# Phase 1 start-up reworked: staged first load, statistics run-ahead over the first twelve steps, and late preparation of the output weights

A Trainium2 kernel in Tile, reviewed for correctness before it was run.

## The reference

~~~python
import numpy as np
import jax
import jax.numpy as jnp
def _softmax(x, axis=-1):
    return jax.nn.softmax(x, axis=axis)
def _gelu(x):
    return jax.nn.gelu(x, approximate=True)
def _silu(x):
    return jax.nn.silu(x)
def _sigmoid(x):
    return jax.nn.sigmoid(x)
def _layernorm(x, axis=-1, eps=1e-5):
    m = jnp.mean(x, axis=axis, keepdims=True)
    v = jnp.var(x, axis=axis, keepdims=True)
    return (x - m) / jnp.sqrt(v + eps)
def _scatter_add(tgt, idx, src, axis=0):
    return tgt.at[idx].add(src)
def _segment_sum(src, seg, n):
    return jax.ops.segment_sum(src, seg, n)
kernel_name = 'mk_conv_seq_d2_conv_nhwc128_bca9bd'
def setup_inputs(seed: int = 0):
    np.random.seed(seed)
    _w = jnp.asarray
    def _rec_inputs():
        import jax
        import jax.numpy as jnp
        _gk = jax.random.key(seed)
        x = -0.0003482 + 1 * jax.random.normal(jax.random.fold_in(_gk, 1), (1, 384, 384, 128), jnp.float32)
        return x
    x = _rec_inputs()
    def _L0_conv_setup():
        import jax, jax.numpy as jnp
        import numpy as np
        EPS = 1e-05
        def _layernorm(x, g, b):
            mu = jnp.mean(x, axis=-1, keepdims=True)
            var = jnp.var(x, axis=-1, keepdims=True)
            return (x - mu) * jax.lax.rsqrt(var + EPS) * g + b
        def _linear(x, W, b):
            return jnp.einsum('...i,oi->...o', x, W) + b
        key = jax.random.key(seed)
        ks = jax.random.split(key, 16)
        B, L, D = (1, 384, 128)
        s = 1.0 / np.sqrt(D)
        inp = {'z': jax.random.normal(ks[0], (B, L, L, D), dtype=jnp.float32), 'norm_g': jnp.ones((D,), jnp.float32), 'norm_b': jnp.zeros((D,), jnp.float32), 'Wa': jax.random.uniform(ks[1], (D, D), jnp.float32, -s, s), 'ba': jax.random.uniform(ks[2], (D,), jnp.float32, -s, s), 'Wb': jax.random.uniform(ks[3], (D, D), jnp.float32, -s, s), 'bb': jax.random.uniform(ks[4], (D,), jnp.float32, -s, s), 'Wga': jax.random.uniform(ks[5], (D, D), jnp.float32, -s, s), 'bga': jax.random.uniform(ks[6], (D,), jnp.float32, -s, s), 'Wgb': jax.random.uniform(ks[7], (D, D), jnp.float32, -s, s), 'bgb': jax.random.uniform(ks[8], (D,), jnp.float32, -s, s), 'Wo': jax.random.uniform(ks[9], (D, D), jnp.float32, -s, s), 'bo': jax.random.uniform(ks[10], (D,), jnp.float32, -s, s), 'Wgo': jax.random.uniform(ks[11], (D, D), jnp.float32, -s, s), 'bgo': jax.random.uniform(ks[12], (D,), jnp.float32, -s, s), 'normo_g': jnp.ones((D,), jnp.float32), 'normo_b': jnp.zeros((D,), jnp.float32)}
        return inp
    _L0_conv_all = _L0_conv_setup()
    _L0_conv_in = {k: v for k, v in _L0_conv_all.items() if k in ('norm_g', 'norm_b', 'Wa', 'ba', 'Wb', 'bb', 'Wga', 'bga', 'Wgb', 'bgb', 'Wo', 'bo', 'Wgo', 'bgo', 'normo_g', 'normo_b', )}
    del _L0_conv_all
    def _L1_conv_setup():
        import jax, jax.numpy as jnp
        import numpy as np
        LN_EPS = 1e-05
        def _layer_norm(x, scale, bias):
            mu = jnp.mean(x, axis=-1, keepdims=True)
            var = jnp.mean(jnp.square(x - mu), axis=-1, keepdims=True)
            return (x - mu) * jax.lax.rsqrt(var + LN_EPS) * scale + bias
        key = jax.random.key(seed)
        ks = jax.random.split(key, 8)
        B, N, C, H = (1, 384, 128, 128)
        s_in = 1.0 / np.sqrt(C)
        s_h = 1.0 / np.sqrt(H)
        return {'pair': jax.random.normal(ks[0], (B, N, N, C), jnp.float32), 'W_left': jax.random.normal(ks[1], (C, H), jnp.float32) * s_in, 'b_left': jnp.zeros((H,), jnp.float32), 'W_right': jax.random.normal(ks[2], (C, H), jnp.float32) * s_in, 'b_right': jnp.zeros((H,), jnp.float32), 'W_gate': jax.random.normal(ks[3], (C, H), jnp.float32) * s_in, 'b_gate': jnp.zeros((H,), jnp.float32), 'W_eq': jax.random.normal(ks[4], (C, H), jnp.float32) * s_in, 'b_eq': jnp.zeros((H,), jnp.float32), 'W_out': jax.random.normal(ks[5], (H, C), jnp.float32) * s_h, 'b_out': jnp.zeros((C,), jnp.float32), 'ln_scale': jnp.ones((C,), jnp.float32), 'ln_bias': jnp.zeros((C,), jnp.float32)}
    _L1_conv_all = _L1_conv_setup()
    _L1_conv_in = {k: v for k, v in _L1_conv_all.items() if k in ('W_left', 'b_left', 'W_right', 'b_right', 'W_gate', 'b_gate', 'W_eq', 'b_eq', 'W_out', 'b_out', 'ln_scale', 'ln_bias', )}
    del _L1_conv_all
    return {
        "x": x,
        "L0_conv_norm_g": _L0_conv_in["norm_g"],
        "L0_conv_norm_b": _L0_conv_in["norm_b"],
        "L0_conv_Wa": _L0_conv_in["Wa"],
        "L0_conv_ba": _L0_conv_in["ba"],
        "L0_conv_Wb": _L0_conv_in["Wb"],
        "L0_conv_bb": _L0_conv_in["bb"],
        "L0_conv_Wga": _L0_conv_in["Wga"],
        "L0_conv_bga": _L0_conv_in["bga"],
        "L0_conv_Wgb": _L0_conv_in["Wgb"],
        "L0_conv_bgb": _L0_conv_in["bgb"],
        "L0_conv_Wo": _L0_conv_in["Wo"],
        "L0_conv_bo": _L0_conv_in["bo"],
        "L0_conv_Wgo": _L0_conv_in["Wgo"],
        "L0_conv_bgo": _L0_conv_in["bgo"],
        "L0_conv_normo_g": _L0_conv_in["normo_g"],
        "L0_conv_normo_b": _L0_conv_in["normo_b"],
        "L1_conv_W_left": _L1_conv_in["W_left"],
        "L1_conv_b_left": _L1_conv_in["b_left"],
        "L1_conv_W_right": _L1_conv_in["W_right"],
        "L1_conv_b_right": _L1_conv_in["b_right"],
        "L1_conv_W_gate": _L1_conv_in["W_gate"],
        "L1_conv_b_gate": _L1_conv_in["b_gate"],
        "L1_conv_W_eq": _L1_conv_in["W_eq"],
        "L1_conv_b_eq": _L1_conv_in["b_eq"],
        "L1_conv_W_out": _L1_conv_in["W_out"],
        "L1_conv_b_out": _L1_conv_in["b_out"],
        "L1_conv_ln_scale": _L1_conv_in["ln_scale"],
        "L1_conv_ln_bias": _L1_conv_in["ln_bias"],
    }
def reference(x, L0_conv_norm_g, L0_conv_norm_b, L0_conv_Wa, L0_conv_ba, L0_conv_Wb, L0_conv_bb, L0_conv_Wga, L0_conv_bga, L0_conv_Wgb, L0_conv_bgb, L0_conv_Wo, L0_conv_bo, L0_conv_Wgo, L0_conv_bgo, L0_conv_normo_g, L0_conv_normo_b, L1_conv_W_left, L1_conv_b_left, L1_conv_W_right, L1_conv_b_right, L1_conv_W_gate, L1_conv_b_gate, L1_conv_W_eq, L1_conv_b_eq, L1_conv_W_out, L1_conv_b_out, L1_conv_ln_scale, L1_conv_ln_bias):
    import jax
    import jax.numpy as jnp
    def _L0_conv_ref(z, norm_g, norm_b, Wa, ba, Wb, bb, Wga, bga, Wgb, bgb, Wo, bo, Wgo, bgo, normo_g, normo_b):
        import jax, jax.numpy as jnp
        import numpy as np
        EPS = 1e-05
        def _layernorm(x, g, b):
            mu = jnp.mean(x, axis=-1, keepdims=True)
            var = jnp.var(x, axis=-1, keepdims=True)
            return (x - mu) * jax.lax.rsqrt(var + EPS) * g + b
        def _linear(x, W, b):
            return jnp.einsum('...i,oi->...o', x, W) + b
        z_n = _layernorm(z, norm_g, norm_b)
        a = _linear(z_n, Wa, ba) * jax.nn.sigmoid(_linear(z_n, Wga, bga))
        b = _linear(z_n, Wb, bb) * jax.nn.sigmoid(_linear(z_n, Wgb, bgb))
        x = jnp.einsum('bijd,bjkd->bikd', a, b)
        x = _layernorm(x, normo_g, normo_b)
        return z + _linear(x, Wo, bo) * jax.nn.sigmoid(_linear(z_n, Wgo, bgo))
    def _L1_conv_ref(pair, W_left, b_left, W_right, b_right, W_gate, b_gate, W_eq, b_eq, W_out, b_out, ln_scale, ln_bias):
        import jax, jax.numpy as jnp
        import numpy as np
        LN_EPS = 1e-05
        def _layer_norm(x, scale, bias):
            mu = jnp.mean(x, axis=-1, keepdims=True)
            var = jnp.mean(jnp.square(x - mu), axis=-1, keepdims=True)
            return (x - mu) * jax.lax.rsqrt(var + LN_EPS) * scale + bias
        left = pair @ W_left + b_left
        right = pair @ W_right + b_right
        gate = jax.nn.sigmoid(pair @ W_gate + b_gate)
        left = left + (pair @ W_eq + b_eq)
        right_sum = jnp.sum(right, axis=2, keepdims=True)
        out = left * right_sum
        out = out * gate
        out = out @ W_out + b_out
        return _layer_norm(out + pair, ln_scale, ln_bias)
    def _gn(v, G=32, eps=1e-5):
        B_, H_, W_, C_ = v.shape
        g = v.reshape(B_, H_, W_, G, C_ // G)
        m = jnp.mean(g, axis=(1, 2, 4), keepdims=True)
        s = jnp.var(g, axis=(1, 2, 4), keepdims=True)
        return ((g - m) / jnp.sqrt(s + eps)).reshape(v.shape)
    def _ln_c(v, eps=1e-6):
        m = jnp.mean(v, axis=-1, keepdims=True)
        s = jnp.var(v, axis=-1, keepdims=True)
        return (v - m) / jnp.sqrt(s + eps)
    def _ln_t(v, eps=1e-5):
        m = jnp.mean(v, axis=-1, keepdims=True)
        s = jnp.var(v, axis=-1, keepdims=True)
        return (v - m) / jnp.sqrt(s + eps)
    def _to_tokens(v):
        B_, H_, W_, C_ = v.shape
        return v.reshape(B_, H_ * W_, C_)
    def _from_tokens(t, like):
        return t.reshape(like.shape)
    x = _L0_conv_ref(x, L0_conv_norm_g, L0_conv_norm_b, L0_conv_Wa, L0_conv_ba, L0_conv_Wb, L0_conv_bb, L0_conv_Wga, L0_conv_bga, L0_conv_Wgb, L0_conv_bgb, L0_conv_Wo, L0_conv_bo, L0_conv_Wgo, L0_conv_bgo, L0_conv_normo_g, L0_conv_normo_b)
    x = _L1_conv_ref(x, L1_conv_W_left, L1_conv_b_left, L1_conv_W_right, L1_conv_b_right, L1_conv_W_gate, L1_conv_b_gate, L1_conv_W_eq, L1_conv_b_eq, L1_conv_W_out, L1_conv_b_out, L1_conv_ln_scale, L1_conv_ln_bias)
    return x
_drawn_inputs = setup_inputs
def setup_inputs(seed=0):
    import zlib
    import numpy as np
    out = dict(_drawn_inputs(seed))
    spreads = {'L0_conv_norm_g': (1.0, 0.2),
     'L0_conv_norm_b': (0.0, 0.1),
     'L0_conv_normo_g': (1.0, 0.2),
     'L0_conv_normo_b': (0.0, 0.1),
     'L1_conv_b_left': (0.0, 0.1),
     'L1_conv_b_right': (0.0, 0.1),
     'L1_conv_b_gate': (0.0, 0.1),
     'L1_conv_b_eq': (0.0, 0.1),
     'L1_conv_b_out': (0.0, 2.0),
     'L1_conv_ln_scale': (1.0, 0.2),
     'L1_conv_ln_bias': (0.0, 0.1)}
    factors = {'L0_conv_bga': 3.422, 'L0_conv_bgb': 3.918, 'L0_conv_bgo': 4.098}
    for name, (base, spread) in spreads.items():
        noise = np.random.default_rng([zlib.crc32(name.encode()), seed]).standard_normal(out[name].shape)
        drawn = base * np.exp(spread * noise) if base else spread * noise
        out[name] = jnp.asarray(drawn.astype(out[name].dtype))
    for name, factor in factors.items():
        out[name] = (out[name] * factor).astype(out[name].dtype)
    return out
~~~

## The kernel before

This version passed the check below.

~~~python
from contextlib import ExitStack
import concourse.bass as bass
import concourse.tile as tile
from concourse import mybir
from concourse.masks import make_identity
from concourse._compat import with_exitstack
FP = mybir.dt.float32
AF = mybir.ActivationFunctionType
ALU = mybir.AluOpType
AX = mybir.AxisListType
PSUM = bass.MemoryType.PSUM
DRAM = bass.MemoryType.DRAM
EPS = 1e-5
@with_exitstack
def kernel_body(ctx: ExitStack, tc: tile.TileContext, ins, out: bass.AP):
    nc = tc.nc
    ctx.enter_context(tc.manual_schedule())
    P = 128
    x = ins["x"][0]
    N, C = x.shape[1], x.shape[2]
    NB = N // P
    y_out = out[0]
    const = ctx.enter_context(tc.tile_pool(name="const", bufs=1))
    dram = ctx.enter_context(tc.tile_pool(name="dram", bufs=1, space=DRAM))
    A = dram.tile([P, N, N], FP, tag="A", name="A")
    B = dram.tile([P, N, N], FP, tag="B", name="B")
    G = dram.tile([N, N, C], FP, tag="G", name="G")
    Z = dram.tile([N, N, C], FP, tag="Z", name="Z")
    X = [dram.tile([P, P, N], FP, tag=f"X{q}", name=f"X{q}") for q in range(NB)]
    def ctile(shape, name):
        return const.tile(shape, FP, tag=name, name=name)
    ident = ctile([P, P], "ident")
    make_identity(nc, ident)
    center = ctile([P, P], "center")
    mhalf = ctile([P, 16], "mhalf")
    nc.gpsimd.memset(mhalf, -0.5)
    def column(name, q=None):
        t = ctile([P, 1], "c_" + name)
        (q or nc.sync).dma_start(out=t, in_=ins[name].rearrange("(c o) -> c o", o=1))
        return t
    def rows(name, q=None):
        t = ctile([P, C], "r_" + name)
        (q or nc.sync).dma_start(out=t, in_=ins[name].partition_broadcast(P))
        return t
    def matrix(name):
        t = ctile([P, P], "m_" + name)
        nc.sync.dma_start(out=t, in_=ins[name])
        return t
    L0, L1 = "L0_conv_", "L1_conv_"
    wT, bcol = {}, {}
    w_o0 = ctile([P, P], "w_o0")
    nb_w, ob_w = ctile([P, P], "nb_w"), ctile([P, P], "ob_w")
    def over(t, n):
        return t[:, None, :].to_broadcast([P, n, C])
    CG, CX, CT, BR = 64, 16, 4, 32
    TS = CX // CT
    NT = NB * (N // CX)
    with tc.tile_pool(name="wprep", bufs=6) as wp, tc.tile_pool(name="p1x", bufs=4) as px, tc.tile_pool(name="p1s", bufs=3) as ps, tc.tile_pool(
        name="p1o", bufs=2
    ) as po, tc.tile_pool(name="p1t", bufs=2, space=PSUM) as ppt, tc.tile_pool(
        name="p1p", bufs=6, space=PSUM
    ) as ppp:
        tiles, turned, bts, gated, b_out_of = {}, {}, {}, {}, []
        def place(n):
            rb, c = divmod(n, N // CX)
            return rb * P, c * CX
        def fetch(n, parts=1):
            if n >= NT:
                return
            r0, c0 = place(n)
            xt = px.tile([P, CX, C], FP, tag="xt", name=f"xt_{n}")
            for k in range(0, CX, CX // parts):
                nc.sync.dma_start(
                    out=xt[:, k : k + CX // parts, :], in_=x[r0 : r0 + P, c0 + k : c0 + k + CX // parts, :]
                )
            tiles[n] = {
                "x": xt,
                "st": ps.tile([P, CX, 6], FP, tag="st", name=f"st_{n}"),
                "mv": ps.tile([P, CX, 2], FP, tag="mv", name=f"mv_{n}"),
                "rstd": ps.tile([P, CX], FP, tag="rstd", name=f"rstd_{n}"),
                "off": ps.tile([P, CX], FP, tag="off", name=f"off_{n}"),
            }
        def statistics(n, t):
            if n >= NT:
                return
            for c in range(t * CT, (t + 1) * CT):
                nc.vector.bn_stats(tiles[n]["st"][:, c, :], tiles[n]["x"][:, c, :])
                nc.vector.bn_aggr(tiles[n]["mv"][:, c, :], tiles[n]["st"][:, c, :])
        def norm_factors(n, c0=0, c1=CX):
            if n >= NT:
                return
            mv, rstd, off = (tiles[n][k][:, c0:c1] for k in ("mv", "rstd", "off"))
            nc.gpsimd.tensor_scalar(rstd, mv[:, :, 1], EPS, None, ALU.add)
            nc.gpsimd.tensor_tensor(rstd, rstd, mhalf[:, 0 : c1 - c0], ALU.pow)
            nc.gpsimd.tensor_tensor(off, mv[:, :, 0], rstd, ALU.mult)
            nc.gpsimd.tensor_scalar(off, off, -1.0, None, ALU.mult)
            if c0 == 0:
                tiles[n]["zn"] = px.tile([P, CX, C], FP, tag="zn", name=f"zn_{n}", bufs=2)
        def normalise(n, t, cs=range(CT)):
            if n >= NT:
                return
            g = tiles[n]
            for c in (t * CT + k for k in cs):
                nc.scalar.activation(
                    g["zn"][:, c, :], g["x"][:, c, :], AF.Identity,
                    bias=g["off"][:, c : c + 1], scale=g["rstd"][:, c : c + 1],
                )
        def residual(n):
            if n >= NT:
                return
            r0, c0 = place(n)
            zb = po.tile([P, CX, C], FP, tag="zb", name=f"zb_{n}")
            nc.gpsimd.tensor_tensor(zb, tiles[n]["x"], over(b_out, CX), ALU.add)
            nc.gpsimd.dma_start(out=Z[r0 : r0 + P, c0 : c0 + CX, :], in_=zb)
        def turn(s):
            n, t = divmod(s, TS)
            if n >= NT:
                return
            ptr = ppt.tile([P, CT, P], FP, tag="ptr", name=f"ptr_{s}")
            for c in range(CT):
                nc.tensor.transpose(ptr[:, c, :], tiles[n]["zn"][:, t * CT + c, :], ident)
            turned[s] = ptr
        def turned_out(s):
            if s // TS >= NT:
                return
            zT = ps.tile([P, CT, P], FP, tag="zT", name=f"zT_{s}")
            nc.scalar.copy(zT, turned[s])
            turned[s] = zT
        def gate(s):
            n, t = divmod(s, TS)
            gs = gated.pop(s)
            gt = tiles[n]["gt"]
            nc.scalar.activation(gt[:, t * CT : (t + 1) * CT, :], gs, AF.Sigmoid)
            if t == TS - 1:
                r0, c0 = place(n)
                nc.gpsimd.dma_start(out=G[r0 : r0 + P, c0 : c0 + CX, :], in_=gt)
                tiles.pop(n - 1, None)
        def step(s):
            n, t = divmod(s, TS)
            r0, c0 = place(n)
            if t == 0:
                fetch(n + 3)
                if n:
                    norm_factors(n + 1)
                tiles[n]["at"] = po.tile([P, CX, P], FP, tag="at", name=f"at_{n}")
                tiles[n]["gt"] = po.tile([P, CX, C], FP, tag="gt", name=f"gt_{n}")
                if c0 % CG == 0:
                    bts[n // (CG // CX)] = po.tile([P, P, CG], FP, tag="bt", name=f"bt_{n}")
            at, bt = tiles[n]["at"], bts[n // (CG // CX)]
            k0 = c0 % CG + t * CT
            zT = turned.pop(s)
            ahead = (n + 1, t - 1) if t else (n, TS - 1)
            def proj(k):
                pk = ppp.tile([P, CT, P], FP, tag="pk", name=f"p{k}_{s}")
                nc.tensor.matmul(pk, lhsT=wT[k], rhs=zT, start=True, stop=True)
                return pk
            def sigmoid(k, pg):
                sg = ps.tile([P, CT, P], FP, tag="sg", name=f"sg{k}_{s}")
                nc.scalar.activation(sg, pg, AF.Sigmoid, bias=bcol["g" + k])
                return sg
            if n == 0:
                statistics(1, t)
                norm_factors(1, t * CT, t * CT + CT)
            statistics(n + 2, t)
            pga, pa = proj("ga"), proj("a")
            sga = sigmoid("a", pga)
            if s:
                gate(s - 1)
            normalise(*ahead, range(CT // 2))
            nc.vector.scalar_tensor_tensor(
                at[:, t * CT : (t + 1) * CT, :], pa, bcol["a"], sga, ALU.add, ALU.mult
            )
            if t == TS - 1:
                nc.gpsimd.dma_start(out=A[:, c0 : c0 + CX, r0 : r0 + P], in_=at)
            pgb = proj("gb")
            sgb = sigmoid("b", pgb)
            turn(s + 1)
            turned_out(s + 1)
            normalise(*ahead, range(CT // 2, CT))
            pb = proj("b")
            nc.vector.scalar_tensor_tensor(
                bt[:, :, k0 : k0 + CT].rearrange("d r c -> d c r"), pb, bcol["b"], sgb, ALU.add, ALU.mult
            )
            pgo = ppp.tile([P, CT, C], FP, tag="pk", name=f"pgo_{s}")
            for c in range(CT):
                nc.tensor.matmul(pgo[:, c, :], lhsT=zT[:, c, :], rhs=wT["go"], start=True, stop=True)
            gs = ps.tile([P, CT, C], FP, tag="gs", name=f"gs_{s}")
            nc.vector.tensor_tensor(gs, pgo, over(gate_bias, CT), ALU.add)
            gated[s] = gs
            if n == 1 and t < 3:
                residual(t)
            if n > 1 and t == 1:
                residual(n + 1)
            if k0 + CT == CG:
                b_out_of.extend((bt, r0, c0 + CX - CG, k) for k in range(0, P, BR))
            if t == TS - 1:
                store_b(len(b_out_of) if n == NT - 1 else 1)
        def store_b(pieces):
            for bt, r0, k0, r in b_out_of[:pieces]:
                nc.sync.dma_start(out=B[:, r0 + r : r0 + r + BR, k0 : k0 + CG], in_=bt[:, r : r + BR, :])
            del b_out_of[:pieces]
        def weight(k, q):
            w = wp.tile([P, P], FP, tag="w", name="w_" + k)
            q.dma_start(out=w, in_=ins[L0 + "W" + k])
            wT[k] = w
        def prepare(k):
            both = ppp.tile([P, CT, P], FP, tag="pk", name="w_" + k)
            pt, pb = both[:, 0, :], both[:, 1, :]
            nc.tensor.transpose(pt, wT[k], ident)
            raw = wp.tile([P, P], FP, tag="raw", name="raw_" + k, bufs=2)
            nc.vector.tensor_copy(raw, pt)
            scaled = ctile([P, P], "wT_" + k)
            nc.vector.tensor_scalar(scaled, raw, og if k == "o" else ng, None, ALU.mult)
            if k in ("go", "o"):
                bias = o_bias if k == "o" else gate_bias
                nc.tensor.matmul(pb, lhsT=ob_w if k == "o" else nb_w, rhs=raw, start=True, stop=True)
                nc.vector.tensor_tensor(bias, pb, bias, ALU.add)
            else:
                nc.tensor.matmul(pb[:, 0:1], lhsT=raw, rhs=nb, start=True, stop=True)
                nc.vector.tensor_tensor(bcol[k], pb[:, 0:1], bcol[k], ALU.add)
            wT[k] = scaled
        fetch(0, TS)
        for k in ("ga", "a", "gb", "b", "go"):
            weight(k, nc.scalar)
        ng, nb = column(L0 + "norm_g"), column(L0 + "norm_b")
        for k in ("ga", "a", "gb", "b"):
            bcol[k] = column(L0 + "b" + k)
        fetch(1)
        gate_bias = rows(L0 + "bgo")
        fetch(2)
        b_out, b_off = rows(L1 + "b_out"), column(L1 + "b_out")
        og, ob, o_bias = column(L0 + "normo_g"), column(L0 + "normo_b"), rows(L0 + "bo")
        weight("o", nc.sync)
        w_left, w_eq, w_right, w_gate, w_out = (
            matrix(L1 + k) for k in ("W_left", "W_eq", "W_right", "W_gate", "W_out")
        )
        b_left, b_eq, b_right, b_gate = (column(L1 + k) for k in ("b_left", "b_eq", "b_right", "b_gate"))
        ln_s, ln_b = rows(L1 + "ln_scale"), rows(L1 + "ln_bias")
        prepare("ga")
        prepare("a")
        for t in range(TS):
            statistics(0, t)
            norm_factors(0, t * CT, t * CT + CT)
            if t < TS - 1:
                normalise(0, t)
            if t == 0:
                turn(0)
                turned_out(0)
                prepare("gb")
                prepare("b")
                nc.vector.tensor_copy(nb_w, nb.to_broadcast([P, P]))
            if t == 1:
                prepare("go")
        for s in range(NT * TS):
            step(s)
            if s == TS:
                nc.vector.tensor_copy(ob_w, ob.to_broadcast([P, P]))
                prepare("o")
                nc.vector.tensor_scalar(center, ident, -1.0 / C, None, ALU.add)
                pc = ppp.tile([P, CT, P], FP, tag="pk", name="pc")[:, 0, :]
                nc.tensor.matmul(pc, lhsT=center, rhs=wT["o"], start=True, stop=True)
                nc.vector.tensor_copy(w_o0, pc)
                nc.vector.tensor_copy(w_o0[0:1, :], o_bias[0:1, :])
                nc.vector.tensor_tensor(w_left, w_left, w_eq, ALU.add)
                nc.vector.tensor_tensor(b_left, b_left, b_eq, ALU.add)
                nc.vector.tensor_scalar(b_right, b_right, float(N), None, ALU.mult)
                nc.vector.tensor_scalar(b_off, b_off, -1.0, None, ALU.mult)
        gate(NT * TS - 1)
    def by_third(t):
        return t.rearrange("i (q p) -> i q p", q=NB)
    sums = ctx.enter_context(tc.tile_pool(name="sums", bufs=1, reuse_waits="tile"))
    x0, s1, s2, rs0 = (sums.tile([P, NB, N], FP, tag=k, name=k) for k in ("x0", "s1", "s2", "rs0"))
    nc.gpsimd.memset(s1, 0.0)
    nc.gpsimd.memset(s2, 0.0)
    LAST, AHEAD, R = 8, 6, 4
    pl = ctx.enter_context(tc.tile_pool(name="p3l", bufs=3, reuse_waits="tile"))
    group = {}
    def load(u):
        if u % R:
            return
        xr = pl.tile([P, R, N], FP, tag="xr", name=f"xr_{u}")
        zr = pl.tile([P, R, NB, C], FP, tag="zr", name=f"zr_{u}")
        gr = pl.tile([P, R, NB, C], FP, tag="gr", name=f"gr_{u}")
        u1 = u % P
        nc.sync.dma_start(out=xr, in_=X[u // P][:, u1 : u1 + R, :])
        nc.sync.dma_start(out=gr, in_=G[u : u + R].rearrange("i (p q) c -> p i q c", q=NB))
        nc.sync.dma_start(out=zr, in_=Z[u : u + R].rearrange("i (p q) c -> p i q c", q=NB))
        g = {"x": xr, "z": zr, "g": gr}
        g["total"] = pl.tile([P, R], FP, tag="total", name=f"total_{u}", bufs=4)
        g["right"] = pl.tile([P, R], FP, tag="right", name=f"right_{u}", bufs=4)
        group[u // R] = g
    def deviation(ib, bank):
        def work(k):
            return sums.tile([P, N], FP, tag="w" + k, name=f"{k}_{ib}")
        v, t, r, sg, sd = (work(k) for k in ("v", "t", "r", "sg", "sd"))
        nc.scalar.activation(t, s1[:, ib, :], AF.Square, scale=1.0 / C)
        yield
        nc.vector.scalar_tensor_tensor(v, s2[:, ib, :], 1.0 / C, t, ALU.mult, ALU.subtract)
        nc.vector.tensor_scalar(v, v, 0.0, EPS, ALU.max, ALU.add)
        nc.scalar.activation(sg, v, AF.Sqrt)
        yield
        nc.vector.reciprocal(r, sg)
        yield
        nc.scalar.activation(t, r, AF.Square)
        nc.vector.scalar_tensor_tensor(t, t, -0.5, v, ALU.mult, ALU.mult)
        yield
        nc.vector.scalar_tensor_tensor(r, t, 1.5, r, ALU.add, ALU.mult)
        yield
        nc.vector.tensor_tensor(sd, v, r, ALU.mult)
        nc.sync.dma_start(out=X[ib][0], in_=sd)
        yield
        yield
        pr = bank(ib)
        for q in range(NB):
            nc.tensor.transpose(pr[:, q * P : (q + 1) * P], r[:, q * P : (q + 1) * P], ident)
        nc.scalar.copy(rs0[:, :, ib * P : (ib + 1) * P], pr.rearrange("p (q i) -> p q i", q=NB))
    def advance(g, n=1):
        for _ in range(n):
            next(g, None)
    with tc.tile_pool(name="p2", bufs=LAST, reuse_waits="tile") as p2, tc.tile_pool(
        name="p2s", bufs=12, reuse_waits="tile"
    ) as p2s, tc.tile_pool(name="p2p", bufs=5, space=PSUM, reuse_waits="tile") as pp2, tc.tile_pool(
        name="p2q", bufs=2, space=PSUM, reuse_waits="tile"
    ) as pq2, tc.tile_pool(name="p2t", bufs=1, space=PSUM, reuse_waits="tile") as pt2:
        factors, squares = {}, []
        def fetch(d):
            if d >= C:
                return
            ad = p2.tile([P, NB, N], FP, tag="ad", name=f"ad_{d}")
            bd = p2.tile([P, NB, N], FP, tag="bd", name=f"bd_{d}")
            nc.sync.dma_start(out=ad, in_=A[d].rearrange("(q p) i -> p q i", p=P))
            nc.sync.dma_start(out=bd, in_=B[d].rearrange("(q p) k -> p q k", p=P))
            factors[d] = ad, bd
        def add_squares():
            while squares:
                sq, ib = squares.pop()
                nc.vector.tensor_tensor(s2[:, ib, :], sq, s2[:, ib, :], ALU.add)
        def product(d, ib):
            ad, bd = factors[d]
            pm = pp2.tile([P, N], FP, tag="pm", name=f"pm_{d}_{ib}")
            for q in range(NB):
                nc.tensor.matmul(
                    pm, lhsT=ad[:, q, ib * P : (ib + 1) * P], rhs=bd[:, q, :],
                    start=(q == 0), stop=(q == NB - 1),
                )
            if d == 0:
                nc.scalar.copy(by_third(x0[:, ib, :]), pm.rearrange("i (p q) -> i q p", q=NB))
                return
            xd = p2s.tile([P, N], FP, tag="xd", name=f"xd_{d}_{ib}")
            nc.vector.tensor_tensor(
                by_third(xd), pm.rearrange("i (p q) -> i q p", q=NB), by_third(x0[:, ib, :]), ALU.subtract
            )
            add_squares()
            sq = pq2.tile([P, N], FP, tag="sq", name=f"sq_{d}_{ib}")
            nc.scalar.activation(sq, xd, AF.Square)
            squares.append((sq, ib))
            nc.gpsimd.tensor_tensor(s1[:, ib, :], s1[:, ib, :], xd, ALU.add)
            nc.sync.dma_start(out=X[ib][d], in_=xd)
        for d in range(AHEAD):
            fetch(d)
        for d in range(C - LAST):
            fetch(d + AHEAD)
            for ib in range(NB):
                product(d, ib)
        for d in range(C - LAST + AHEAD, C):
            fetch(d)
        behind = None
        for ib in range(NB):
            if ib == NB - 1:
                load(0)
                load(R)
            for d in range(C - LAST, C):
                product(d, ib)
                if behind:
                    advance(behind)
            add_squares()
            behind = deviation(
                ib, lambda b: pt2.tile([P, N], FP, tag="pr", name=f"pr_{b}")
                if b < NB - 1 else pp.tile([P, N], FP, tag="ptr", name="pr_last")
            )
        advance(behind, 2)
    with tc.tile_pool(name="p3s", bufs=4, reuse_waits="tile") as ps, tc.tile_pool(
        name="p3g", bufs=4, reuse_waits="tile"
    ) as pg3, tc.tile_pool(name="p3y", bufs=2, space=PSUM, reuse_waits="tile") as pyp, tc.tile_pool(
        name="p3p", bufs=1, space=PSUM, reuse_waits="tile"
    ) as pp:
        pairs, hs, wos = {}, {}, {}
        def of(u):
            return group[u // R], u % R
        def turn(u):
            g, i = of(u)
            ptr = pp.tile([P, N], FP, tag="ptr", name=f"ptr3_{u}")
            for q in range(NB):
                nc.tensor.transpose(ptr[:, q * P : (q + 1) * P], pairs[u][:, q, :], ident)
            pairT = ps.tile([P, N], FP, tag="pairT", name=f"pairT_{u}")
            nc.scalar.activation(pairT, ptr, AF.Identity, bias=b_off, accum_out=g["total"][:, i : i + 1])
            hs[u] = pairT
        def out_weights(u):
            g, i = of(u)
            w_o = ps.tile([P, P], FP, tag="w_o", name=f"w_o_{u}")
            nc.scalar.activation(w_o, w_out, AF.Copy, scale=g["right"][:, i : i + 1])
            wos[u] = w_o
        def gate_product(u):
            pleft, sg = hs[u]
            h = ps.tile([P, N], FP, tag="h", name=f"h_{u}", bufs=8)
            nc.vector.scalar_tensor_tensor(h, pleft, b_left, sg, ALU.add, ALU.mult)
            hs[u] = h
        def layer_1(u):
            g, i = of(u)
            if i == 0:
                g["res"] = pg3.tile([P, R, NB, C], FP, tag="res", name=f"res_{u}")
                g["st"] = pg3.tile([P, R, NB, 6], FP, tag="st3", name=f"st3_{u}")
                g["mv"] = pg3.tile([P, R, NB, 2], FP, tag="mv3", name=f"mv3_{u}")
            pf = pyp.tile([P, NB, C], FP, tag="pf", name=f"pf_{u}")
            h, w_o = hs.pop(u), wos.pop(u)
            for q in range(NB):
                nc.tensor.matmul(pf[:, q, :], lhsT=h[:, q * P : (q + 1) * P], rhs=w_o, start=True, stop=True)
            nc.vector.tensor_tensor(g["res"][:, i], pf, pairs.pop(u), ALU.add)
        def layer_0(u, v):
            now, past = 0 <= u < N, 0 <= v < N
            if now:
                g, i = of(u)
                py = pyp.tile([P, NB, C], FP, tag="py", name=f"py_{u}")
                for q in range(NB):
                    nc.tensor.matmul(
                        py[:, q, :], lhsT=g["x"][:, i, q * P : (q + 1) * P], rhs=w_o0, start=True, stop=True
                    )
                pairs[u] = ps.tile([P, NB, C], FP, tag="pair", name=f"pair_{u}", bufs=12)
            for q in range(NB):
                if now:
                    nc.vector.scalar_tensor_tensor(
                        py[:, q, :], py[:, q, :], rs0[:, q, u : u + 1], g["g"][:, i, q, :], ALU.mult, ALU.mult
                    )
                if past:
                    b, k = of(v)
                    nc.vector.bn_stats(b["st"][:, k, q, :], b["res"][:, k, q, :])
            if now:
                nc.vector.tensor_tensor(pairs[u], py, g["z"][:, i], ALU.add)
            if past:
                for q in range(NB):
                    nc.vector.bn_aggr(b["mv"][:, k, q, :], b["st"][:, k, q, :])
        def norm_factors(u):
            if u % R:
                return
            g, _ = of(u)
            rs = pg3.tile([P, R, NB], FP, tag="rs1", name=f"rs1_{u}")
            nc.gpsimd.tensor_scalar(rs, g["mv"][:, :, :, 1], EPS, None, ALU.add)
            nc.gpsimd.tensor_tensor(rs, rs, mhalf[:, 0 : R * NB].rearrange("p (r q) -> p r q", r=R), ALU.pow)
            off = pg3.tile([P, R, NB], FP, tag="off", name=f"off_{u}")
            nc.gpsimd.tensor_tensor(off, g["mv"][:, :, :, 0], rs, ALU.mult)
            nc.gpsimd.tensor_scalar(off, off, -1.0, None, ALU.mult)
            g["rs"], g["off"] = rs, off
        def normalise(u):
            g, i = of(u)
            for q in range(NB):
                nc.scalar.activation(
                    g["res"][:, i, q, :], g["res"][:, i, q, :], AF.Identity,
                    bias=g["off"][:, i, q : q + 1], scale=g["rs"][:, i, q : q + 1],
                )
        def project(u):
            pairT = hs[u]
            pleft = pyp.tile([P, N], FP, tag="pleft", name=f"pleft_{u}")
            nc.tensor.matmul(pleft, lhsT=w_left, rhs=pairT, start=True, stop=True)
            pg = pp.tile([P, 512], FP, tag="pg", name=f"pg_{u}")
            nc.tensor.matmul(pg[:, 0:N], lhsT=w_gate, rhs=pairT, start=True, stop=True)
            g = group.get(u // R - 1) if u % R == 0 else None
            if g:
                right(g, pg)
            sg = ps.tile([P, N], FP, tag="sg3", name=f"sg3_{u}")
            nc.scalar.activation(sg, pg[:, 0:N], AF.Sigmoid, bias=b_gate)
            if g:
                nc.scalar.activation(g["right"], pg[:, N : N + R], AF.Identity, bias=b_right)
            hs[u] = pleft, sg
        def right(g, pg):
            nc.tensor.matmul(pg[:, N : N + R], lhsT=w_right, rhs=g["total"], start=True, stop=True)
        def last_right(u):
            if u == N:
                g, pg = group[N // R - 1], pp.tile([P, 512], FP, tag="pg", name="pg_last")
                right(g, pg)
                nc.scalar.activation(g["right"], pg[:, N : N + R], AF.Identity, bias=b_right)
        def store(u):
            if u >= N - 2 * R:
                g, i = of(u)
                res = g["res"][:, i]
                nc.vector.tensor_tensor(res, res, over(ln_s, NB), ALU.mult)
                nc.vector.tensor_tensor(res, res, over(ln_b, NB), ALU.add)
                nc.sync.dma_start(out=y_out[u].rearrange("(p q) c -> p q c", q=NB), in_=res)
            elif u % R == 0:
                g = group.pop(u // R)
                res = g["res"].rearrange("p r q c -> p (r q) c")
                nc.gpsimd.tensor_tensor(res, res, over(ln_s, R * NB), ALU.mult)
                nc.gpsimd.tensor_tensor(res, res, over(ln_b, R * NB), ALU.add)
                nc.sync.dma_start(out=y_out[u : u + R].rearrange("i (p q) c -> p i q c", q=NB), in_=g["res"])
        stages = (
            (load, -2 * R), (gate_product, 3), (turn, 2), (out_weights, 7), (layer_1, 8), (layer_0, 0),
            (norm_factors, 12), (normalise, 13), (project, 2), (last_right, 2), (store, 17),
        )
        for u in range(N + stages[-1][1]):
            for stage, lag in stages:
                if stage is layer_0:
                    stage(u, u - 8)
                elif 0 <= u - lag < N or (stage is last_right and u - lag == N):
                    stage(u - lag)
            advance(behind)
_INS = ["x"] + [
    "L0_conv_" + k
    for k in (
        "norm_g norm_b Wa ba Wb bb Wga bga Wgb bgb Wo bo Wgo bgo normo_g normo_b".split()
    )
] + [
    "L1_conv_" + k
    for k in (
        "W_left b_left W_right b_right W_gate b_gate W_eq b_eq W_out b_out ln_scale ln_bias".split()
    )
]
_OUT = (1, 384, 384, 128)
def kernel(**inputs):
    import numpy as _np
    import concourse.bacc as _bacc
    import concourse.tile as _tile
    from concourse import mybir as _mybir
    from concourse.bass_utils import run_bass_kernel_spmd as _run
    nc = _bacc.Bacc("TRN2", target_bir_lowering=False, num_devices=1)
    arrays, args = {}, {}
    for name in _INS:
        a = _np.ascontiguousarray(inputs[name])
        arrays[f"in_{name}_dram"] = a
        args[name] = nc.dram_tensor(
            f"in_{name}_dram", a.shape, _mybir.dt.from_np(a.dtype), kind="ExternalInput"
        ).ap()
    out = nc.dram_tensor("out_0_dram", _OUT, FP, kind="ExternalOutput").ap()
    with _tile.TileContext(nc) as tc:
        kernel_body(tc, args, out)
    r = _run(nc, [arrays], core_ids=[0])
    return r.results[0]["out_0_dram"]
~~~

## The change

The change shortens the start of the projection phase. The first x tile's four loads are interleaved with the small bias loads, and a small Sigmoid is issued early so the activation table is resident before real work. The statistics become a column stream that gains two extra columns per step during steps 4 to 11, so early steps are not doubly loaded. Factors and residuals follow explicit tables until step 12. The layer-0 output weight and the layer-1 constants are built in three pieces after steps 12, 13 and 14.

~~~diff
--- before.py
+++ after.py
@@ -63,28 +63,31 @@
         tiles, turned, bts, gated, b_out_of = {}, {}, {}, {}, []
         def place(n):
             rb, c = divmod(n, N // CX)
             return rb * P, c * CX
-        def fetch(n, parts=1):
+        def fetch(n):
+            for _ in fetch_parts(n, 1):
+                pass
+        def fetch_parts(n, parts):
             if n >= NT:
                 return
             r0, c0 = place(n)
             xt = px.tile([P, CX, C], FP, tag="xt", name=f"xt_{n}")
-            for k in range(0, CX, CX // parts):
-                nc.sync.dma_start(
-                    out=xt[:, k : k + CX // parts, :], in_=x[r0 : r0 + P, c0 + k : c0 + k + CX // parts, :]
-                )
             tiles[n] = {
                 "x": xt,
                 "st": ps.tile([P, CX, 6], FP, tag="st", name=f"st_{n}"),
                 "mv": ps.tile([P, CX, 2], FP, tag="mv", name=f"mv_{n}"),
                 "rstd": ps.tile([P, CX], FP, tag="rstd", name=f"rstd_{n}"),
                 "off": ps.tile([P, CX], FP, tag="off", name=f"off_{n}"),
             }
-        def statistics(n, t):
-            if n >= NT:
-                return
-            for c in range(t * CT, (t + 1) * CT):
+            for k in range(0, CX, CX // parts):
+                nc.sync.dma_start(
+                    out=xt[:, k : k + CX // parts, :], in_=x[r0 : r0 + P, c0 + k : c0 + k + CX // parts, :]
+                )
+                yield
+        def statistics(first, last):
+            for k in range(first, min(last, NT * CX)):
+                n, c = divmod(k, CX)
                 nc.vector.bn_stats(tiles[n]["st"][:, c, :], tiles[n]["x"][:, c, :])
                 nc.vector.bn_aggr(tiles[n]["mv"][:, c, :], tiles[n]["st"][:, c, :])
         def norm_factors(n, c0=0, c1=CX):
             if n >= NT:
@@ -134,14 +137,22 @@
             if t == TS - 1:
                 r0, c0 = place(n)
                 nc.gpsimd.dma_start(out=G[r0 : r0 + P, c0 : c0 + CX, :], in_=gt)
                 tiles.pop(n - 1, None)
+        CATCH_UP = 3 * TS
+        FIRST_FACTORS = {
+            0: ((1, 0, 4),), 1: ((1, 4, 8),), 2: ((1, 8, 12),), 3: ((1, 12, 16),),
+            4: ((2, 0, 4),), 5: ((2, 4, 12),), 6: ((2, 12, 16),), 7: ((3, 0, 8),), 9: ((3, 8, 16),),
+        }
+        FIRST_RESIDUALS = {3: 0, 6: 1, 8: 2, 10: 3}
+        def columns_ahead(s):
+            return CX + CT * s + 2 * min(max(s - TS, 0), 2 * TS)
         def step(s):
             n, t = divmod(s, TS)
             r0, c0 = place(n)
             if t == 0:
                 fetch(n + 3)
-                if n:
+                if s >= CATCH_UP:
                     norm_factors(n + 1)
                 tiles[n]["at"] = po.tile([P, CX, P], FP, tag="at", name=f"at_{n}")
                 tiles[n]["gt"] = po.tile([P, CX, C], FP, tag="gt", name=f"gt_{n}")
                 if c0 % CG == 0:
@@ -157,17 +168,17 @@
             def sigmoid(k, pg):
                 sg = ps.tile([P, CT, P], FP, tag="sg", name=f"sg{k}_{s}")
                 nc.scalar.activation(sg, pg, AF.Sigmoid, bias=bcol["g" + k])
                 return sg
-            if n == 0:
-                statistics(1, t)
-                norm_factors(1, t * CT, t * CT + CT)
-            statistics(n + 2, t)
+            statistics(columns_ahead(s), columns_ahead(s + 1))
+            for m, c0, c1 in FIRST_FACTORS.get(s, ()):
+                norm_factors(m, c0, c1)
             pga, pa = proj("ga"), proj("a")
             sga = sigmoid("a", pga)
             if s:
                 gate(s - 1)
-            normalise(*ahead, range(CT // 2))
+            if s >= CATCH_UP:
+                normalise(*ahead, range(CT // 2))
             nc.vector.scalar_tensor_tensor(
                 at[:, t * CT : (t + 1) * CT, :], pa, bcol["a"], sga, ALU.add, ALU.mult
             )
             if t == TS - 1:
@@ -175,9 +186,11 @@
             pgb = proj("gb")
             sgb = sigmoid("b", pgb)
             turn(s + 1)
             turned_out(s + 1)
-            normalise(*ahead, range(CT // 2, CT))
+            if s == 0:
+                normalise(0, 2)
+            normalise(*ahead, range(CT // 2 if s >= CATCH_UP else 0, CT))
             pb = proj("b")
             nc.vector.scalar_tensor_tensor(
                 bt[:, :, k0 : k0 + CT].rearrange("d r c -> d c r"), pb, bcol["b"], sgb, ALU.add, ALU.mult
             )
@@ -186,11 +199,12 @@
                 nc.tensor.matmul(pgo[:, c, :], lhsT=zT[:, c, :], rhs=wT["go"], start=True, stop=True)
             gs = ps.tile([P, CT, C], FP, tag="gs", name=f"gs_{s}")
             nc.vector.tensor_tensor(gs, pgo, over(gate_bias, CT), ALU.add)
             gated[s] = gs
-            if n == 1 and t < 3:
-                residual(t)
-            if n > 1 and t == 1:
+            if s < CATCH_UP:
+                if s in FIRST_RESIDUALS:
+                    residual(FIRST_RESIDUALS[s])
+            elif t == 1:
                 residual(n + 1)
             if k0 + CT == CG:
                 b_out_of.extend((bt, r0, c0 + CX - CG, k) for k in range(0, P, BR))
             if t == TS - 1:
@@ -209,25 +223,51 @@
             nc.tensor.transpose(pt, wT[k], ident)
             raw = wp.tile([P, P], FP, tag="raw", name="raw_" + k, bufs=2)
             nc.vector.tensor_copy(raw, pt)
             scaled = ctile([P, P], "wT_" + k)
-            nc.vector.tensor_scalar(scaled, raw, og if k == "o" else ng, None, ALU.mult)
-            if k in ("go", "o"):
-                bias = o_bias if k == "o" else gate_bias
-                nc.tensor.matmul(pb, lhsT=ob_w if k == "o" else nb_w, rhs=raw, start=True, stop=True)
-                nc.vector.tensor_tensor(bias, pb, bias, ALU.add)
+            nc.vector.tensor_scalar(scaled, raw, ng, None, ALU.mult)
+            if k == "go":
+                nc.tensor.matmul(pb, lhsT=nb_w, rhs=raw, start=True, stop=True)
+                nc.vector.tensor_tensor(gate_bias, pb, gate_bias, ALU.add)
             else:
                 nc.tensor.matmul(pb[:, 0:1], lhsT=raw, rhs=nb, start=True, stop=True)
                 nc.vector.tensor_tensor(bcol[k], pb[:, 0:1], bcol[k], ALU.add)
             wT[k] = scaled
-        fetch(0, TS)
+        def last_weights():
+            nc.vector.tensor_copy(ob_w, ob.to_broadcast([P, P]))
+            nc.vector.tensor_scalar(center, ident, -1.0 / C, None, ALU.add)
+            pt = ppp.tile([P, CT, P], FP, tag="pk", name="pt_o")[:, 0, :]
+            nc.tensor.transpose(pt, wT["o"], ident)
+            raw, scaled = (wp.tile([P, P], FP, tag="raw", name=k + "_o", bufs=2) for k in ("raw", "scaled"))
+            nc.vector.tensor_copy(raw, pt)
+            nc.vector.tensor_scalar(scaled, pt, og, None, ALU.mult)
+            yield
+            nc.vector.tensor_tensor(w_left, w_left, w_eq, ALU.add)
+            nc.vector.tensor_tensor(b_left, b_left, b_eq, ALU.add)
+            yield
+            both = ppp.tile([P, CT, P], FP, tag="pk", name="both_o")
+            nc.tensor.matmul(both[:, 0, :], lhsT=center, rhs=scaled, start=True, stop=True)
+            nc.tensor.matmul(both[:, 1, :], lhsT=ob_w, rhs=raw, start=True, stop=True)
+            nc.vector.tensor_scalar(b_right, b_right, float(N), None, ALU.mult)
+            nc.vector.tensor_scalar(b_off, b_off, -1.0, None, ALU.mult)
+            nc.vector.tensor_copy(w_o0, both[:, 0, :])
+            nc.vector.tensor_tensor(o_bias, both[:, 1, :], o_bias, ALU.add)
+            nc.vector.tensor_copy(w_o0[0:1, :], o_bias[0:1, :])
+        warm = wp.tile([P, 16], FP, tag="warm", name="warm", bufs=1)
+        x_parts = fetch_parts(0, TS)
+        next(x_parts)
         for k in ("ga", "a", "gb", "b", "go"):
             weight(k, nc.scalar)
+        nc.scalar.activation(warm, mhalf, AF.Sigmoid)
         ng, nb = column(L0 + "norm_g"), column(L0 + "norm_b")
         for k in ("ga", "a", "gb", "b"):
             bcol[k] = column(L0 + "b" + k)
+            if k in ("a", "b"):
+                next(x_parts)
+        for _ in x_parts:
+            pass
+        gate_bias = rows(L0 + "bgo")
         fetch(1)
-        gate_bias = rows(L0 + "bgo")
         fetch(2)
         b_out, b_off = rows(L1 + "b_out"), column(L1 + "b_out")
         og, ob, o_bias = column(L0 + "normo_g"), column(L0 + "normo_b"), rows(L0 + "bo")
         weight("o", nc.sync)
@@ -235,37 +275,30 @@
             matrix(L1 + k) for k in ("W_left", "W_eq", "W_right", "W_gate", "W_out")
         )
         b_left, b_eq, b_right, b_gate = (column(L1 + k) for k in ("b_left", "b_eq", "b_right", "b_gate"))
         ln_s, ln_b = rows(L1 + "ln_scale"), rows(L1 + "ln_bias")
+        def first_quarter(t):
+            statistics(t * CT, t * CT + CT)
+            norm_factors(0, t * CT, t * CT + CT)
+        first_quarter(0)
+        normalise(0, 0)
         prepare("ga")
         prepare("a")
-        for t in range(TS):
-            statistics(0, t)
-            norm_factors(0, t * CT, t * CT + CT)
-            if t < TS - 1:
-                normalise(0, t)
-            if t == 0:
-                turn(0)
-                turned_out(0)
-                prepare("gb")
-                prepare("b")
-                nc.vector.tensor_copy(nb_w, nb.to_broadcast([P, P]))
-            if t == 1:
-                prepare("go")
+        turn(0)
+        turned_out(0)
+        first_quarter(1)
+        normalise(0, 1)
+        prepare("gb")
+        prepare("b")
+        first_quarter(2)
+        nc.vector.tensor_copy(nb_w, nb.to_broadcast([P, P]))
+        prepare("go")
+        first_quarter(3)
+        later = last_weights()
         for s in range(NT * TS):
             step(s)
-            if s == TS:
-                nc.vector.tensor_copy(ob_w, ob.to_broadcast([P, P]))
-                prepare("o")
-                nc.vector.tensor_scalar(center, ident, -1.0 / C, None, ALU.add)
-                pc = ppp.tile([P, CT, P], FP, tag="pk", name="pc")[:, 0, :]
-                nc.tensor.matmul(pc, lhsT=center, rhs=wT["o"], start=True, stop=True)
-                nc.vector.tensor_copy(w_o0, pc)
-                nc.vector.tensor_copy(w_o0[0:1, :], o_bias[0:1, :])
-                nc.vector.tensor_tensor(w_left, w_left, w_eq, ALU.add)
-                nc.vector.tensor_tensor(b_left, b_left, b_eq, ALU.add)
-                nc.vector.tensor_scalar(b_right, b_right, float(N), None, ALU.mult)
-                nc.vector.tensor_scalar(b_off, b_off, -1.0, None, ALU.mult)
+            if s >= CATCH_UP:
+                next(later, None)
         gate(NT * TS - 1)
     def by_third(t):
         return t.rearrange("i (q p) -> i q p", q=NB)
     sums = ctx.enter_context(tc.tile_pool(name="sums", bufs=1, reuse_waits="tile"))
~~~

## The check

The check is the build for the chip, then a run in the instruction-level simulator with its race detector on. The run must end, and the outputs must be finite and agree with the reference within bounds. The ways it can end:

A. it passes
B. a data race: two accesses to the same memory (SBUF, PSUM or DRAM) that nothing orders, a PSUM bank conflict among them
C. a semaphore race: a wait that different increments can meet, or an increment or clear that is not ordered with a wait and can change what the wait sees
D. deadlock or hang: instructions wait on each other for ever, whether the build finds the cycle, the simulator stops, or the run times out
E. NaN or inf turns up in an output or on the way
F. wrong values: finite, but they differ from the reference by more than the check allows
G. a read of memory that was never written or still holds another tile's data, or an access out of bounds
H. the build refuses the kernel: no space, an operand or instruction that the hardware rules do not allow, or a check of the builder such as low-precision accumulation
I. the chip stops the program with an error

## The review, before the run

**Least trusted place: the new statistics schedule against the factor table.** `columns_ahead(s)` at s = 0..12 gives 16, 20, 24, 28, 32, 38, 44, 50, 56, 62, 68, 74, 80.
- Tile 1 is complete in step 3, tile 2 in step 6 (columns 0–6, 6–12, 12–16), tile 3 in step 9 and tile 4 in step 11.
- From step 12 the value is 32 + 4s, which is tile n+2, as before. Consecutive ranges share endpoints, so no column is skipped or repeated.
- `FIRST_FACTORS` never runs ahead. (2,0,4) is at step 4 with 6 columns ready, and (2,4,12) at step 5 with 12. (2,12,16) is at step 6, (3,0,8) at step 7 with exactly 8, and (3,8,16) at step 9 with 16.
- `norm_factors(4)` at step 12 follows tile 4's last column in step 11. Each first entry has `c0 == 0`, so `zn` exists before use. The widest slice in the table is 8, within `mhalf`'s 16.

**Normalise before turn.** `ahead` is quarter s+3. Quarters 0 and 1 are done in the prologue, and quarter 2 by `if s == 0: normalise(0, 2)`. Quarter 3 follows in the same step. `turn(s + 1)` therefore always finds its quarter written. Below step 12 the second call covers all four columns, so skipping the first half loses nothing. Factors lead their readers: (3,2) at step 11 needs columns 8–12, made in step 9.

**Slots.**
- `xt` (4): `fetch(4)` at step 4 needs tile 0, whose residual is at step 3. `fetch(5)` at 8 needs residual 1 at 6, `fetch(6)` at 12 needs residual 2 at 8, and `fetch(7)` at 16 needs residual 3 at 10.
- Tile 3 is fetched at step 0 and first read at 6. Tile 4 is fetched at 4 and read at 9. Tile 5 is fetched at 8 and read at 12.
- `mv` (3): `mv_3` at step 6 replaces `mv_0`. `mv_4` at 9 replaces `mv_1`, whose factors ended at 3. `mv_5` at 12 replaces `mv_2`, whose factors ended at 6.
- `rstd`/`off` (3): tile 3 at step 7 replaces tile 0, last read in step 0. Tile 4 at 12 replaces tile 1, last read in step 4.
- `zn` (2): `zn_2` at step 5 follows `turn(3)` in step 2, and `zn_3` at 9 follows `turn(7)` in step 6.
- Every wait points to earlier work in program order, so no cycle appears across the SP, Pool, ACT and DVE queues.

**Residual coverage.** Tiles 0–3 come from the table. From step 13, `elif t == 1: residual(n + 1)` gives 4, 5, … to the end. Z is written fully and once. `tiles.pop(n - 1, None)` first removes tile 0 at step 8, after its residual.

**Staged load.** One `next` before the weights, one after `ba`, one after `bb`, then the drain: four parts at columns 0, 4, 8 and 12, all issued before `first_quarter(0)`. `tiles[0]` is set before the first yield.

**`last_weights`.**
- The three resumptions fall after steps 12, 13 and 14, well before w_o0, w_left, b_right and b_off are read in phase 3.
- `raw` and `scaled` fill the two `raw` slots, whose old holders were finished in the prologue.
- `lhsT=center, rhs=scaled` has the same operands as the old product. `ob_w` against the unscaled `raw` gives the same bias. `w_o0` is copied before its row 0 is replaced.
- Nothing else reads `wT["o"]`, which now stays untransposed.

**PSUM.** `both_o` takes two `start=True` matmuls in one bank before either half is read. The Trainium skill's page "PSUM — Partial Sum Buffer" says that such a start clears flag bits over the bank and leaves the data. `pgo` and `pg` already use this pattern, including a read of one half after a matmul to the other. Banks remain 2 + 6.

**Other points.** `warm` reads the initialised `mhalf` and is never consumed. The constant `wT_o` (512 bytes per partition) is gone and `warm` adds 64, so space does not grow. `nb_w` is still written before `prepare("go")`. At the end `min(last, NT * CX)` stops the statistics. The arithmetic is unchanged apart from order.

Chances: A 94%, B 1%, C 0.5%, D 1.5%, E 0.5%, F 1%, G 0.5%, H 0.7%, I 0.3%.

Forecast: A.

## The result

The version produced NaN or inf.

~~~text
NonfiniteError: A_62 has 512 nan elements, 0.3472222222222222%
~~~

## The repair

A later version passed the same check. Against the failing version:

~~~diff
--- before.py
+++ after.py
@@ -170,8 +170,8 @@
                 nc.scalar.activation(sg, pg, AF.Sigmoid, bias=bcol["g" + k])
                 return sg
             statistics(columns_ahead(s), columns_ahead(s + 1))
-            for m, c0, c1 in FIRST_FACTORS.get(s, ()):
-                norm_factors(m, c0, c1)
+            for factors in FIRST_FACTORS.get(s, ()):
+                norm_factors(*factors)
             pga, pa = proj("ga"), proj("a")
             sga = sigmoid("a", pga)
             if s:
~~~

## Why

**The fault.** `step(s)` begins with `r0, c0 = place(n)`, which gives the row and column of the current tile. The change adds this loop inside the same function:

`for m, c0, c1 in FIRST_FACTORS.get(s, ()):`

A Python `for` target is an ordinary local name of the function. At a step that has an entry, `c0` after the loop is therefore the factor table's column, not the tile's. The old code passed `t * CT, t * CT + CT` straight to `norm_factors` and rebound nothing.

**Who reads `c0` afterwards.** `if c0 % CG == 0` and `k0 = c0 % CG + t * CT` run before the loop and are correct. Two readers come later:
- `nc.gpsimd.dma_start(out=A[:, c0 : c0 + CX, r0 : r0 + P], in_=at)`, when `t == TS - 1`;
- `b_out_of.extend((bt, r0, c0 + CX - CG, k) ...)`, when `k0 + CT == CG`.

The second first runs at s = 15 (n = 3, t = 3). The table's last key is 9, so B is stored correctly. `gate` has its own `c0` from its own call to `place`.

**The arithmetic.** With TS = 4, the store of A happens at s = 3, 7, 11 and so on, and the table has entries at 3 and 7. All of this is in the first row block, r0 = 0.
- s = 3, tile 0: the entry is `(1, 12, 16)`, so `c0` is 12 instead of 0. Tile 0 goes to columns 12–27 instead of 0–15.
- s = 7, tile 1: the entry is `(3, 0, 8)`, so `c0` is 0 instead of 16. Tile 1 goes to columns 0–15 instead of 16–31.
- s = 11, tile 2: there is no entry, `c0` is 32, and the store is right.

Together the first two stores cover columns 0–27. Columns 28–31 of rows 0–127 are never written. That is 4 × 128 = 512 elements in each channel `A[d]`. One channel holds 384 × 384 = 147456 elements, and 512 / 147456 = 0.3472 %. Both numbers match the message.

The simulator fills memory that was never written with NaN. Phase 2 loads each channel with `nc.sync.dma_start(out=ad, in_=A[d]...)`, so the check reports NaN rather than a wrong value. The written columns are wrong too: 0–15 hold tile 1, and 16–27 hold tile 0's columns 4–15.

**The repair.** `for factors in FIRST_FACTORS.get(s, ()):` with `norm_factors(*factors)` passes the same three numbers and leaves `c0` alone. Both stores of A then return to columns 0–15 and 16–31. This cures the cause: the missing columns are written and the swapped ones are put right. The new name `factors` is local to `step`, so it does not touch the `factors` dictionary of phase 2. The repair has no other lines. The staged load, the statistics stream, the factor and residual tables and `last_weights` stand unchanged in the passing version.

**Not settled.** The message does not say what the 62 in `A_62` counts, nor which instruction triggered the check. The percentage shows that the count is taken over 147456 elements, which is the size of one 384 × 384 channel and also of one `ad` tile.

## On a chip

Yes: by the code, the two stores go to wrong addresses whatever checks them, so columns 0–27 of A in the first row block hold other columns' data and columns 28–31 hold whatever was in that DRAM before. Each of these columns enters the sum over j, so outputs of rows 0–127 would be wrong, probably finite and without an error. This rests on the code and was not run on a chip.

## The review in hindsight

The review passed over the fault in the step headed "the new statistics schedule against the factor table". It checked the values in `FIRST_FACTORS` against the columns ready and concluded "`FIRST_FACTORS` never runs ahead". That is correct, but it looked at the loop only as calls to `norm_factors` and did not ask whether its targets were fresh names.

The unchanged line `r0, c0 = place(n)` stands at the top of the same function. Searching `step` for later uses of `c0` would have found the store of A, and s = 3 with `(1, 12, 16)` would have shown the address 12 where 0 was due.

The review also proved coverage for only one of the DRAM arrays: "Z is written fully and once". The same count for A, which phase 2 reads whole, would have exposed columns 28–31. Instead, "The arithmetic is unchanged apart from order" closed the matter for stores the diff did not show as edited. E was given 0.5 %. The slot, schedule and weight checks are consistent with the passing version, which keeps all those lines.

## What to carry to other kernels

When a change adds a loop or an unpacking inside a long Python builder function, list every name it binds and look for later reads of those names in the same function, in lines the diff leaves untouched as well. For every DRAM scratch array, work out the destination slices with numbers over the trips the change affects, and confirm that they tile the array. A NaN count that factors into a slice shape, here 4 × 128, can hint at the columns that were missed; confirm it against the slices.
